# A change to a kernel

A Trainium2 kernel in raw Bass. Each change is traced through the code before it is run; then its result is given, and at the end why.

## The inputs

The reference program's inputs, by name, type and shape:

~~~text
x: float32 [8, 100, 256]
ctx_2048: float32 [8, 1444, 256]
mask_BxSxS2_ff0: float32 [8, 100, 1444]
mask_BxS2_bk0: bool [8, 1444]
L0_xattn_decay: float32 []
L0_xattn_W_in: float32 [256, 256]
L0_xattn_b_in: float32 [256]
L0_xattn_W_out: float32 [256, 256]
L0_xattn_b_out: float32 [256]
L0_xattn_gamma: float32 [256]
L0_xattn_beta: float32 [256]
L0_ffn_gate_weight: float32 [16, 256]
L0_ffn_gate_up_weights: float32 [16, 352, 256]
L0_ffn_down_weights: float32 [16, 256, 176]
L0_ffn_shared_gate_up: float32 [704, 256]
L0_ffn_shared_down: float32 [256, 352]
L1_ffn_gate_weight: float32 [8, 256]
L1_ffn_gate_lora_A: float32 [16, 256]
L1_ffn_gate_lora_B: float32 [8, 16]
L1_ffn_gate_up_proj: float32 [8, 256, 256]
L1_ffn_down_proj: float32 [8, 128, 256]
L1_ffn_gup_lora_A: float32 [8, 16, 256]
L1_ffn_gup_lora_B: float32 [8, 256, 16]
L1_ffn_down_lora_A: float32 [8, 16, 128]
L1_ffn_down_lora_B: float32 [8, 256, 16]
L2_xattn_Wq: float32 [256, 256]
L2_xattn_bq: float32 [256]
L2_xattn_Wk: float32 [256, 256]
L2_xattn_bk: float32 [256]
L2_xattn_Wv: float32 [256, 256]
L2_xattn_bv: float32 [256]
L2_ffn_gate_weight: float32 [32, 256]
L2_ffn_gate_up_proj: float32 [32, 192, 256]
L2_ffn_down_proj: float32 [32, 256, 96]
L2_ffn_similarity: float32 [32, 32]
L3_ffn_Wr: float32 [32, 256]
L3_ffn_U: float32 [32, 256, 16]
L3_ffn_V: float32 [32, 16, 256]
L3_ffn_attr: float32 [32, 32]
L3_ffn_Wa: float32 [1, 32]
~~~

## The kernel

This version passes the check below. Parts that the changes do not touch are left out, as marked.

~~~python
from contextlib import ExitStack
import numpy as np
import concourse.bass as bass
from concourse import mybir
F32 = mybir.dt.float32
F32R = mybir.dt.float32r
BF16 = mybir.dt.bfloat16
U32 = mybir.dt.uint32
U8 = mybir.dt.uint8
ACT = mybir.ActivationFunctionType
ALU = mybir.AluOpType
AX = mybir.AxisListType
B, Q, D, T = 8, 100, 256, 1444
TOK = B * Q
DM = D // 128
HT = TOK // 2
PAST = T - Q
HEADS, HD = 16, 16
SETS, GRP, PAD = 4, 4, 32
VW = HD + 1
LN_EPS = 1e-5
FAR = -1.0e30
FULL = PAST // 128
# ... lines 24 to 29 stand in the diff
class Ffn:
    chunks_before = 0
    def __init__(self, name, norm, experts, top, chunks, shared=0, gated=True):
        self.name, self.E, self.K, self.C, self.shared, self.gated = name, experts, top, chunks, shared, gated
        self.rep = 128 // experts
# ... lines 35 to 38 left out
        self.cols = DM * (2 if gated else 1) * 128
        self.head = 3 - chunks % 2
    def loop(self, eng, step):
        for c in range(self.head):
            step(c, c % 2)
        pairs = (self.C - 1 - self.head) // 2
# ... lines 45 to 48 left out
        step(self.C - 1, (self.C - 1) % 2)
FFN0 = Ffn("l0", "n2", 16, 4, 25, shared=3)
FFN1 = Ffn("l1", "n4", 8, 2, 8)
FFN2 = Ffn("l2", "n6", 32, 8, 24)
FFN3 = Ffn("l3", "n8", 32, 2, 4, gated=False)
# ... lines 54 to 70 left out
class Chain:
    def __init__(self, eng, sem):
        self.eng, self.sem, self.n, self.base = eng, sem, 0, 0
    def add(self, ins):
        ins.then_inc(self.sem, 1)
        self.n += 1
    def wait(self):
        self.eng.wait_ge(self.sem, self.base + self.n)
    def link(self, ins):
        self.add(ins)
        self.wait()
    def enter(self, i, first, per):
        self.base = (i - first) * per
# ... lines 84 to 88 left out
def build(nc, d, out):
    ctx = ExitStack()
    with ctx:
        def sb(name, shape, dt=F32):
            return ctx.enter_context(nc.sbuf_tensor("sb_" + name, shape, dt))
        sems = {}
        def sem(name):
            if name not in sems:
                sems[name] = ctx.enter_context(nc.semaphore(name))
            return sems[name]
# ... lines 99 to 104 stand in the diff
        yT = sb("yT", [128, DM, TOK])
        ident = sb("ident", [128, 128])
        flip = sb("flip", [128, 128])
        identb = sb("identb", [Q, Q], BF16)
# ... lines 109 to 115 left out
        WC = FFN0.cols + D
        wraw = [sb(f"wraw{i}", [128, WC]) for i in range(2)]
        sg = [sb(f"sg{i}", [128, HT]) for i in range(2)]
        hb = [sb(f"hb{i}", [128, HT]) for i in range(2)]
        gate = {0: sb("gate0", [128, DM, 16]), 1: sb("gate1", [128, DM, 8]),
                2: sb("gate2", [128, DM, 32]), 3: sb("gate3", [128, DM, 32])}
        awcol = sb("awcol", [128, 1])
        awmat = sb("awmat", [128, 128])
        simb = sb("simb", [128, 128])
        with ExitStack() as halves:
            def half(name, n):
                return halves.enter_context(nc.sbuf_tensor("sb_" + name, [128, n], F32R))
            whi = [half(f"whi{i}", WC) for i in range(2)]
            wlo = [half(f"wlo{i}", WC) for i in range(2)]
# ... lines 130 to 133 left out
        parts = nc.dram_tensor("parts", (3, B, D, T), BF16).ap()
        merged_w = nc.dram_tensor("merged_w", (FFN1.C, 128, WC), F32).ap()
        def ar(at, n, p=128):
            return arena[0:p, at:at + n]
# ... lines 138 to 174 stand in the diff
        rsum = ar(28530, B, Q)
        v8 = ar(28540, B * 8, Q).rearrange("p (b k) -> p b k", b=B)
        i8 = ar(28610, B * 8, Q).bitcast(U32).rearrange("p (b k) -> p b k", b=B)
# ... lines 178 to 184 left out
        first = ar(6440, B * 16, Q).rearrange("p (b j i) -> p b j i", b=B, j=4)
# ... lines 186 to 195 left out
        pr = [tl(1200 * i, 1200).rearrange("p (c q) -> p c q", c=NCH) for i in range(2)]
        qs = [tl(2400 + 800 * i, 800).bitcast(BF16).rearrange("p (h q) -> p h q", h=HEADS) for i in range(2)]
        xs = [tl(4000 + 768 * i, 768, Q).bitcast(BF16).rearrange("p (h t r) -> p h t r", h=HEADS, t=6) for i in range(2)]
        xr = tl(5536, D, Q).rearrange("p (h r) -> p h r", h=HEADS)
        nm = [tl(5792 + 8 * i, 8, Q).bitcast(BF16) for i in range(2)]
        ot = tl(5808, SETS * Q)
# ... lines 202 to 206 left out
        bias = [ar(11920 + T * i, T, Q) for i in range(2)]
        sc = ar(14808, T, Q)
        pb = [ar(16252, T, Q), ar(27000, T, Q)]
# ... lines 210 to 222 left out
        def v_load(eng, b):
            eng.dma_start(vnat[:, 0:FULL, :], d["ctx"][bass.ds(b, 1), 0:FULL * 128, :]
                          .rearrange("a (c p) d -> p (a c) d", p=128)).then_inc(sem("in_vnat"), 16)
            eng.dma_start(vnat[0:CA, FULL:NCH, :], d["ctx"][bass.ds(b, 1), FULL * 128:T, :]
# ... lines 227 to 236 left out
        def _(sp):
            def load(name, dst, src, **kw):
                sp.dma_start(dst, src, **kw).then_inc(sem(name), 16)
            load("in_x", x[:, :, :], d["x"].rearrange("b q d -> q b d"))
            load("in_const", ident[:, :], d["ident"])
# ... lines 242 to 247 stand in the diff
            load("in_l0w", bout_b, d["b_out"].partition_broadcast(Q))
            load("in_l0w", gam_b, d["gamma"].partition_broadcast(Q))
# ... lines 250 to 266 stand in the diff
            for e in range(8):
                s = slice(16 * e, 16 * e + 16)
                load("in_blk", bblk[s, :, :].rearrange("p c (g n) -> p c g n", g=2)[:, :, :, s],
                     d["gupB"][e].rearrange("r c g f -> r c g f"))
# ... lines 271 to 286 stand in the diff
                        sp.wait_ge(sem("ffn_wl"), 2 * f.base + 2 * c - 2)
                    sp.dma_start(wraw[k][:, 0:f.cols + D], w[bass.ds(c, 1), :, :].rearrange("a p n -> p (a n)"))\
                        .then_inc(sem(f"{f.name}_w{k}"), 16)
                f.loop(sp, step)
            ffn_loads(FFN0, d["l0_w"])
            sp.wait_ge(sem("l1_vfree"), 1)
            v_load(sp, 1)
            with sp.Fori(0, (B - 2) // 2) as i:
                for k in range(2):
                    b = i * 2 + (k + 2)
                    sp.wait_ge(sem("l1_vfree"), b)
                    sp.sem_inc(sem("sp_turns"), 1)
                    v_load(sp, b)
                    for s in range(SETS):
                        sp.wait_ge(sem("l1_sc"), b * (3 * HEADS) + 3 * GRP * (s + 1))
                        sp.sem_inc(sem("sp_turns"), 1)
                        stack_loads(sp, b, k, s)
            sp.wait_ge(sem("merged_out"), 32)
            ffn_loads(FFN1, merged_w)
            def key_loads(name, b, k, masked):
                sp.wait_ge(sem(name + "_sc"), b + 1)
                sp.sem_inc(sem("sp_turns"), 1)
                sp.dma_start(ctT[k][:, :, :], d["ctxT"][bass.ds(b, 1), :, :].rearrange("a (m p) k -> p (a m) k", p=128))\
                    .then_inc(sem(f"{name}_ink{k}"), 16)
                sp.wait_ge(sem(name + "_scfree"), b + 1)
                sp.sem_inc(sem("sp_turns"), 1)
                if masked:
                    sp.dma_start(bias[k], d["mask"][bass.ds(b, 1), :, :].rearrange("a q k -> q (a k)"))\
                        .then_inc(sem(f"{name}_inm{k}"), 16)
                else:
                    sp.dma_start(mk8[k], d["bkmask"][bass.ds(b, 1), :].rearrange("a k -> (a k)").partition_broadcast(Q))\
                        .then_inc(sem(f"{name}_inm{k}"), 16)
            def value_loads(name, b, k):
                sp.wait_ge(sem(name + "_o"), b + 1)
                sp.sem_inc(sem("sp_turns"), 1)
                sp.dma_start(vn2[k][:, 0:FULL, :], d["ctx"][bass.ds(b, 1), 0:FULL * 128, :]
                             .rearrange("a (c p) d -> p (a c) d", p=128)).then_inc(sem(f"{name}_inv{k}"), 16)
                at = FULL * 128
                for j, n in enumerate(CB):
                    sp.dma_start(vn2[k][0:n, FULL + j, :], d["ctx"][bass.ds(b, 1), at:at + n, :]
                                 .rearrange("a p d -> p (a d)")).then_inc(sem(f"{name}_inv{k}"), 16)
                    at += n
            def single_loads(name, masked):
                key_loads(name, 0, 0, masked)
                with sp.Fori(0, B // 2 - 1) as i:
# ... lines 332 to 338 left out
            sp.wait_ge(sem("w_ready"), w_count("l1r"))
            load("in_qkv", wqkv[:, :, :, :], d["wqkvT"].rearrange("w (m p) e -> p w m e", p=128))
            load("in_qkv", bqk[:, :, :], d["bqk"])
            load("in_qkv", bv_b, d["bv"].partition_broadcast(Q))
            single_loads("l2a", True)
            ffn_loads(FFN2, d["l2_w"])
            sp.wait_ge(sem("w_ready"), w_count("l2r"))
            single_loads("l3a", False)
            ffn_loads(FFN3, d["l3_w"])
            for j in range(4):
                sp.wait_ge(sem("l3_x"), j + 1)
                sp.dma_start(out[2 * j:2 * j + 2, :, :].rearrange("b q d -> q b d"), x[:, 2 * j:2 * j + 2, :])\
                    .then_inc(sem("out_done"), 16)
            sp.wait_ge(sem("out_done"), 64)
        @block.gpsimd
        def _(pool):
            ch = Chain(pool, sem("pool_own"))
            def wait_register(name, value):
                pool.wait_ge(sem(name), value)
                pool.sem_inc(sem("pool_turns"), 1)
            pool.memset(mhalf[:, :], -0.5).then_inc(sem("mhalf_set"), 1)
# ... lines 360 to 366 stand in the diff
            ch.link(pool.memset(farb[:, :], 0.0))
            pool.affine_select(out=farb[:, :], in_=farb[:, :], pattern=[[-1, Q]], compare_op=ALU.is_ge, fill=FAR,
                               base=0, channel_multiplier=1).then_inc(sem("far_ready"), 1)
            def norm(name):
                pool.wait_ge(sem("stat"), NORMS.index(name) + 1)
                ch.link(pool.tensor_scalar(rstd[:, :], mv[:, :, 1], LN_EPS, None, ALU.add))
# ... lines 373 to 375 left out
            def low_halves(f, n):
                for m in range(DM):
                    pool.wait_ge(sem("xhi"), DM * n + m + 1)
                    pool.tensor_tensor(xlo[:, m, :], xnT[:, m, :], xhi[:, m, :], ALU.subtract).then_inc(sem("xlo"), 1)
                def step(c, k):
                    for part, (a, z) in enumerate(((0, f.cols), (f.cols, f.cols + D))):
                        wait_register("ffn_wh", 2 * f.base + 2 * c + (part + 1))
                        pool.tensor_tensor(wlo[k][:, a:z], wraw[k][:, a:z], whi[k][:, a:z], ALU.subtract)\
                            .then_inc(sem("ffn_wl"), 1)
                f.loop(pool, step)
            def prepare_queries(b, k, step):
# ... lines 387 to 391 left out
                elif step == 1:
                    ins = pool.tensor_tensor(xr, src, xs[k][:, :, 0, :], ALU.subtract)
                elif step == 2:
                    ins = pool.tensor_copy(xs[k][:, :, 3:5, :], xr.unsqueeze(2).broadcast_to([Q, HEADS, 2, HD]))
                else:
                    ins = pool.tensor_tensor(xs[k][:, :, 5, :], xr, xs[k][:, :, 3, :], ALU.subtract)
                ins.then_inc(sem("l1_xs"), 1)
                wait_register("l1_xs", b * 4 + (step + 1))
            def copy_values(b, k, c):
# ... lines 401 to 407 left out
                if c == NCH - 1:
                    pool.wait_ge(sem("l1_vaug"), b * NCH + NCH)
                    pool.sem_inc(sem("l1_vfree"), 1)
            def masks(b, nk, k=None):
                for h in range(HEADS):
                    wait_register("l1_exp", (b * HEADS + h) * 4 + 8)
                    tail = pr[h % 2][0:CA, FULL:NCH, :]
                    pool.affine_select(out=tail, in_=tail, pattern=[[-CA, 2], [1, Q]], compare_op=ALU.is_ge, fill=0.0,
                                       base=PAST - FULL * 128, channel_multiplier=-1).then_inc(sem("l1_masked"), 1)
                    if nk is not None and h < NCH:
# ... lines 418 to 429 stand in the diff
                pool.wait_ge(sem("value_ones"), k + 1)
            norm("n3")
            pool.wait_ge(sem("xn"), xn_count("n3"))
# ... lines 433 to 445 left out
            low_halves(FFN1, 1)
# ... lines 447 to 451 left out
            with pool.Fori(0, B // 2) as i:
                b = i * 2
                stage_queries("l2a", yT, b, 0)
                stage_queries("l2a", yT, b + 1, 1)
# ... lines 456 to 458 left out
            pool.wait_ge(sem("xnT"), xnT_count("n7"))
            with pool.Fori(0, B // 2) as i:
                b = i * 2
                stage_queries("l3a", xnT, b, 0)
                stage_queries("l3a", xnT, b + 1, 1)
            norm("n8")
            low_halves(FFN3, 3)
        @block.scalar
        def _(act):
            ch = Chain(act, sem("act_own"))
# ... lines 469 to 485 stand in the diff
                        act.wait_ge(sem("tr"), tr_count(name, 4 * (j + 1)))
                        act.activation(dst[:, m, j * HT:(j + 1) * HT], ps[:, 2 * j + m, 0:HT], ACT.Copy)\
                            .then_inc(sem("xnT"), 1)
            def router(r, f):
                act.wait_ge(sem("r_shift"), ROUTERS.index(r) + 1)
                act.activation(rp[:, 0:B * f.E], rp[:, 0:B * f.E], ACT.Exp).then_inc(sem("r_exp"), 1)
                for j in range(2):
                    act.wait_ge(sem("r_wT"), ROUTERS.index(r) * B + 4 * (j + 1))
                    act.activation(Wb[:, j * HT:(j + 1) * HT], ps[:, 5 + j, 0:HT], ACT.Copy)\
                        .then_inc(sem("w_ready"), 1)
            def weights_high(f, c, k, part):
                a, z = ((0, f.cols), (f.cols, f.cols + D))[part]
                if part == 0:
                    act.wait_ge(sem(f"{f.name}_w{k}"), 16 * (c // 2 + 1) if isinstance(c, int) else c[1])
                c = c[0] if isinstance(c, tuple) else c
                if not isinstance(c, int) or c >= 2:
                    act.wait_ge(sem(f.name + ("_gu_done", "_down_done")[part]), 2 * c - 2)
                act.activation(whi[k][:, a:z], wraw[k][:, a:z], ACT.Copy).then_inc(sem("ffn_wh"), 1)
            def tokens_high(f):
                for m in range(DM):
                    act.wait_ge(sem("xnT"), xnT_count(f.norm))
                    act.activation(xhi[:, m, :], xnT[:, m, :], ACT.Copy).then_inc(sem("xhi"), 1)
                for part in range(2):
                    weights_high(f, 0, 0, part)
            def ffn(f):
                nm = f.name
                def high(c, hf):
# ... lines 513 to 515 left out
                    act.activation(hhi[hf][:, :], hb[hf][:, :], ACT.Copy).then_inc(sem("ffn_hh"), 1)
# ... lines 517 to 529 left out
                pairs = (f.C - 1 - f.head) // 2
# ... lines 531 to 534 left out
                        step(c + 1, 1 - f.head % 2, i * 16 + 16 * ((f.head + 2) // 2 + 1))
                step(f.C - 1, (f.C - 1) % 2, None)
                high(f.C - 1, 1)
                for m in range(DM):
# ... lines 539 to 544 stand in the diff
            act.wait_ge(sem("w_ready"), w_count("l0"))
            for n in range(3):
                act.wait_ge(sem(f"parts_out{n}"), 16 * ((DM * B + 2 - n) // 3))
            v_load(act, 0)
# ... lines 549 to 553 left out
            def query_copy(b, k, n):
                act.wait_ge(sem("l1_qtr"), b * 2 + (n + 1))
                act.activation(qs[k][0:96, 8 * n:8 * n + 8, :],
                               ps[0:96, 7, :].bitcast(BF16)[:, 0:8 * Q].rearrange("p (h q) -> p h q", h=8), ACT.Copy)\
                    .then_inc(sem("bank7"), 1)
            def max_copy(b, k, s):
                act.wait_ge(sem("l1_mtr"), b * SETS + (s + 1))
                act.activation(qs[k][96:97, GRP * s:GRP * s + GRP, :],
                               ps[96:97, 7, 0:GRP * Q].rearrange("p (h q) -> p h q", h=GRP), ACT.Copy).then_inc(sem("bank7"), 1)
            def sums_copies(b):
                act.wait_ge(sem("l1_pv"), b * HEADS + (HEADS + 2))
                for g in range(GRP):
                    act.activation(ot[32 * g:32 * g + VW, :], ps[32 * g:32 * g + VW, 6, 0:SETS * Q], ACT.Copy).then_inc(sem("l1_ot"), 1)
            def exps(b, h):
                n = b * HEADS + h
                act.wait_ge(sem("l1_pv"), n + 1)
                for j in range(3):
                    act.wait_ge(sem("l1_sc"), n * 3 + (j + 1 + 6 * HEADS))
                    for c0, c1, rows in (((0, 4, 128),), ((4, 8, 128),), ((8, 10, 128), (10, 12, CA)))[j]:
                        act.activation(pr[h % 2][0:rows, c0:c1, :],
                                       ps[0:rows, 3 + j, (c0 - 4 * j) * Q:(c1 - 4 * j) * Q].rearrange("p (c q) -> p c q", q=Q),
                                       ACT.Exp, scale=HD ** -0.5).then_inc(sem("l1_exp"), 1)
# ... lines 576 to 600 left out
            router("l1r", FFN1)
            ffn(FFN1)
            transposed("n5")
            def single(name):
                act.sem_inc(sem(name + "_pt"), 3)
                def body(b, k):
                    act.wait_ge(sem(name + "_max"), b + 1)
                    act.activation(pb[k], sc, ACT.Exp, bias=nmx, accum_out=ssum).then_inc(sem(name + "_exp"), 1)
                    for j in range(3):
                        act.wait_ge(sem(name + "_ptr"), b * 3 + (j + 1))
                        if j < 2:
                            act.activation(ptt[:, 4 * j:4 * j + 4, :],
                                           ps[:, 3 + j, 0:4 * Q].rearrange("p (c q) -> p c q", c=4), ACT.Copy)\
                                .then_inc(sem(name + "_pt"), 1)
                        else:
                            ch.add(act.activation(ptt[:, 8:10, :],
                                                  ps[:, 5, 0:2 * Q].rearrange("p (c q) -> p c q", c=2), ACT.Copy))
                            ch.add(act.activation(ptt[0:CB[0], 10, :], ps[0:CB[0], 5, 2 * Q:3 * Q], ACT.Copy))
                            act.activation(ptt[0:CB[1], 11, :], ps[0:CB[1], 5, 3 * Q:4 * Q], ACT.Copy)\
                                .then_inc(sem(name + "_pt"), 1)
                with act.Fori(0, B // 2) as i:
                    b = i * 2
                    ch.enter(i, 0, 4)
                    body(b, 0)
                    body(b + 1, 1)
                    ch.leave(B // 2, 4)
# ... lines 627 to 634 left out
            tokens_high(FFN3)
            router("l3r", FFN3)
            ffn(FFN3)
        @block.tensor
# ... lines 639 to 647 stand in the diff
                    pe.wait_ge(sem("merged"), 2 * (c - 1))
                k = 2 + 2 * (c % 2)
                for m in range(DM):
                    last = mm(ps[:, k, m * 256:m * 256 + 256], agup[:, m * 128:m * 128 + 128], bblk[:, c, :], True, True)
                last = mm(ps[:, k + 1, 0:D], adn[:, c, :], bdn, True, True)
                last.then_inc(sem("lora"), 1)
            for m in range(DM):
                last = mm(ps[:, 6, m * 8:m * 8 + 8], glA[:, m * 128:m * 128 + 128], glB, True, True)
            last.then_inc(sem("lora_gate"), 1)
            pe.wait_ge(sem("wkv_ready"), 1)
            pe.wait_ge(sem("in_l0w"), 96)
            for e in range(DM):
                for m in range(DM):
                    last = mm(ps[:, 7, e * B:(e + 1) * B], winT[:, m, e * 128:e * 128 + 128], wkv[:, m, :], m == 0, m == DM - 1)
            last.then_inc(sem("s1_done"), 1)
            pe.wait_ge(sem("s1_ready"), 2)
            for b in range(B):
                for m in range(DM):
                    last = mm(ps[0:Q, b // 2, (b % 2) * D:(b % 2) * D + D], s1r[:, m, b, :], woutT[:, m, :], m == 0, m == DM - 1)
            last.then_inc(sem("summed"), 1)
            def transposes(name):
                for b in range(B):
                    pe.wait_ge(sem("xn"), xn_count(name, b + 1))
                    for m in range(DM):
                        last = pe.transpose(ps[:, 2 * (b // 4) + m, (b % 4) * Q:(b % 4) * Q + Q],
                                            xn[:, b, m * 128:m * 128 + 128], ident[0:Q, 0:Q])
                    last.then_inc(sem("tr"), 1)
            def router(name, r, f, n):
                pe.wait_ge(sem("xnT"), xnT_count(name))
                for b in range(B):
                    for m in range(DM):
                        last = mm(ps[0:Q, 4, b * f.E:(b + 1) * f.E], xnT[:, m, b * Q:(b + 1) * Q], gate[n][:, m, :], m == 0, m == DM - 1)
                last.then_inc(sem("r_logits"), 1)
                if r == "l2r":
                    pe.wait_ge(sem("l2r_onehot"), 1)
                    for b in range(B):
                        last = pe.transpose(ps[:, 5 + b // 4, (b % 4) * Q:(b % 4) * Q + Q],
                                            oh[:, b * 256 + 128:b * 256 + 256], ident[0:Q, 0:Q])
# ... lines 686 to 694 left out
            def ffn(f):
# ... lines 696 to 712 left out
                def down(c, k, hf, first):
# ... lines 714 to 716 left out
                    for m in range(DM):
                        at = f.cols + m * 128
                        last = products(ps[:, 4 + 2 * m + hf, 0:HT], whi[k], wlo[k], at, at + 128, hhi[hf][:, :], hlo[hf][:, :],
                                        first, True, skip_group_check=True)
# ... lines 721 to 760 left out
            def skip_turns(turn, n):
                pe.wait_ge(sem("bank7"), turn)
                pe.sem_inc(sem("bank7"), n)
            def a_head(b, k, h):
# ... lines 765 to 770 left out
                for j, a in enumerate(A0):
                    pe.wait_ge(sem("l1_amax"), b * (3 * HEADS) + (3 * h + j + 1))
# ... lines 773 to 831 left out
            pe.sem_inc(sem("l1_pv"), 2)
            pe.sem_inc(sem("l1_sc"), 6 * HEADS)
# ... lines 834 to 855 left out
            pe.wait_ge(sem("xnT"), xnT_count("n5"))
# ... lines 857 to 872 left out
            def single(name, new):
# ... lines 874 to 906 left out
                pe.sem_inc(sem(name + "_sc"), 2)
                pe.sem_inc(sem(name + "_o"), 2)
# ... lines 909 to 925 left out
            pe.wait_ge(sem("xnT"), xnT_count("n7"))
            single("l3a", False)
            transposes("n8")
            router("n8", "l3r", FFN3, 3)
            pe.wait_ge(sem("w_ready"), w_count("l3r"))
            for hf in range(2):
                last = mm(ps[:, 1 + 2 * hf, 0:HT], awmat[:, :], Wb[:, hf * HT:(hf + 1) * HT], True, True)
            last.then_inc(sem("l3_gate"), 1)
            ffn(FFN3)
        @block.vector
        def _(dve):
            ch = Chain(dve, sem("dve_own"))
# ... lines 938 to 978 stand in the diff
                ch.wait()
                for b in range(B):
                    last = dve.bn_aggr(mv[:, b, :], stat[:, b, :])
# ... lines 982 to 984 left out
                dve.wait_ge(sem("rstd"), NORMS.index(name) + 1)
            def norm(name, src=x):
                stats(name, src)
# ... lines 988 to 1001 stand in the diff
                add(dve.tensor_tensor(xn[:, 2 * j:2 * j + 2, :], xn[:, 2 * j:2 * j + 2, :], ps[0:Q, j, :].rearrange("q (b d) -> q b d", b=2), ALU.add))
            ch.wait()
            link(dve.tensor_tensor(xn[:, :, :], xn[:, :, :], bc(bout_b.unsqueeze(1), [Q, B, D]), ALU.add))
            norm("n1", xn)
            dve.wait_ge(sem("xn"), xn_count("n1"))
            link(dve.tensor_tensor(xn[:, :, :], xn[:, :, :], bc(gam_b.unsqueeze(1), [Q, B, D]), ALU.mult))
            link(dve.tensor_tensor(x[:, :, :], x[:, :, :], xn[:, :, :], ALU.add))
            link(dve.tensor_tensor(x[:, :, :], x[:, :, :], bc(bet_b.unsqueeze(1), [Q, B, D]), ALU.add))
            def router(r, f):
# ... lines 1011 to 1015 left out
                link(dve.tensor_reduce(rmx, v3(rl), AX.X, ALU.max))
                dve.tensor_tensor(v3(rp), v3(rl), bc(rmx.unsqueeze(2), [Q, B, E]), ALU.subtract).then_inc(sem("r_shift"), 1)
                dve.wait_ge(sem("r_exp"), ROUTERS.index(r) + 1)
                link(dve.tensor_reduce(rsum, v3(rp), AX.X, ALU.add))
                link(dve.reciprocal(rsum, rsum))
                link(dve.tensor_tensor(v3(rp), v3(rp), bc(rsum.unsqueeze(2), [Q, B, E]), ALU.mult))
# ... lines 1022 to 1024 left out
                ch.wait()
                for b in range(B):
                    add(dve.max_index(i8[:, b, :], v8[:, b, :], src[:, b, :]))
                ch.wait()
# ... lines 1029 to 1033 left out
                if r != "l2r":
                    link(ins)
                    link(dve.tensor_reduce(v3(rsel), o.rearrange("q b k e -> q b e k"), AX.X, ALU.add))
                    link(dve.tensor_tensor(w, v3(rp), v3(rsel), ALU.mult))
# ... lines 1038 to 1043 left out
                else:
# ... lines 1045 to 1052 left out
                    ch.wait()
# ... lines 1054 to 1057 left out
                    ch.wait()
# ... lines 1059 to 1062 left out
                    ch.wait()
# ... lines 1064 to 1081 left out
                if r == "l3r":
# ... lines 1083 to 1086 left out
                    ch.wait()
            def ffn(f):
                nm = f.name
                def unit(c, hf, weighted):
                    if f.gated:
                        dve.wait_ge(sem("ffn_silu"), 2 * f.base + 2 * c + (hf + 1))
                        if weighted:
                            link(dve.tensor_tensor(sg[hf][:, :], sg[hf][:, :], Wb[:, hf * HT:(hf + 1) * HT], ALU.mult))
# ... lines 1095 to 1100 left out
                    dve.tensor_tensor(hb[hf][:, :], a, o, ALU.mult).then_inc(sem(nm + "_h"), 1)
                def low(c, hf):
                    dve.wait_ge(sem("ffn_hh"), 2 * f.base + 2 * c + (hf + 1))
                    dve.tensor_tensor(hlo[hf][:, :], hb[hf][:, :], hhi[hf][:, :], ALU.subtract).then_inc(sem("ffn_hl"), 1)
# ... lines 1105 to 1110 left out
                head = f.C if f.C <= 4 else 3
                for c in range(head):
                    step(c, c >= f.shared)
                if head < f.C:
                    with dve.Fori(head, f.C, 1) as c:
                        ch.enter(c, head, 2)
                        step(c, True)
                        ch.leave(f.C - head, 2)
                low(f.C - 1, 1)
                dve.wait_ge(sem(nm + "_down_done"), 2 * f.C)
                for m in range(DM):
                    dve.tensor_copy(yT[:, m, HT:TOK], ps[:, 5 + 2 * m, 0:HT]).then_inc(sem("ffn_yT"), 1)
                for j in range(4):
                    dve.wait_ge(sem("ffn_back"), 4 * f.index + j + 1)
                    o = ps[0:Q, j, :].rearrange("q (b d) -> q b d", b=2)
                    ins = dve.tensor_tensor(x[:, 2 * j:2 * j + 2, :], x[:, 2 * j:2 * j + 2, :], o, ALU.add)
                    if nm == "l3":
                        ins.then_inc(sem("l3_x"), 1)
                    else:
# ... lines 1130 to 1135 stand in the diff
            ffn(FFN0)
            norm("n3")
            def l1_o(b):
# ... lines 1139 to 1141 left out
                link(dve.tensor_tensor(att[:, :, :], o[:, :, 0:HD], bc(den[:, :].unsqueeze(2), [Q, HEADS, HD]), ALU.mult))
                dve.sem_inc(sem("bank7"), 1)
                xb = x[:, bass.ds(b, 1), :].rearrange("q a d -> q (a d)")
                add(dve.tensor_tensor(xb, xb, att[:, :, :].rearrange("q h v -> q (h v)"), ALU.add))
            def l1_a(b, k):
                for h in range(HEADS):
# ... lines 1148 to 1150 left out
                    for j in range(3):
                        dve.wait_ge(sem("l1_a"), b * (3 * HEADS) + (3 * h + j + 1))
                        dve.tensor_reduce(mx[:, h % GRP, j:j + 1], ps[0:Q, j, 0:AW], AX.X, ALU.max).then_inc(sem("l1_amax"), 1)
                    if h % GRP == GRP - 1:
                        dve.wait_ge(sem("l1_amax"), b * (3 * HEADS) + (3 * h + 6))
                        dve.tensor_reduce(nm[k][:, GRP * s:GRP * s + GRP], mx[:, :, :], AX.X, ALU.max, negate=True)\
# ... lines 1157 to 1160 left out
            with dve.Fori(1, B // 2) as i:
                ch.enter(i, 1, 6)
# ... lines 1163 to 1166 left out
                ch.leave(B // 2 - 1, 6)
            l1_o(B - 1)
            ch.wait()
            norm("n4")
            router("l1r", FFN1)
            ffn(FFN1)
# ... lines 1173 to 1181 left out
            def single(name, masked):
                def front(b, k, n):
# ... lines 1184 to 1190 left out
                    dve.scalar_tensor_tensor(sc, flat, D ** -0.5, bias[k], ALU.mult, ALU.add).then_inc(sem(name + "_scfree"), 1)
                    dve.wait_ge(sem(name + "_scfree"), b + 3)
                    dve.tensor_reduce(nmx, sc, AX.X, ALU.max, negate=True).then_inc(sem(name + "_max"), 1)
                def middle(b, k):
# ... lines 1195 to 1198 left out
                    dve.tensor_scalar(pb[k], pb[k], rsm, None, ALU.mult).then_inc(sem(name + "_p"), 1)
                def end(b):
# ... lines 1201 to 1203 left out
                dve.sem_inc(sem(name + "_scfree"), 2)
                dve.sem_inc(sem(name + "_ofree"), 1)
# ... lines 1206 to 1296 left out
~~~

## The check

Each version is built for the chip and then run in the instruction-level simulator with its race detector on. The run must end, and the outputs must be finite and agree with the reference within bounds. A version can fail by a data race, a semaphore race, a deadlock, NaN or inf, wrong values, a read of memory that it has not written, or a refusal by the build. The simulator fills memory that was never written with NaN and refuses most reads of bytes that still belong to an earlier tile.

## Change 1, to the kernel above

~~~diff
--- before.py
+++ after.py
@@ -24,6 +24,9 @@
 NCH = 12
 CA = (T - FULL * 128) // 2
 CB = (PAST - FULL * 128, Q)
+UNITS = DM * B
+RING = 11
+EARLY = 10
 LAG = 3
 AW = T // 3 + 1
 A0 = (0, T // 3, T - AW)
@@ -99,6 +102,8 @@
         x = sb("x", [Q, B, D])
         xn = sb("xn", [Q, B, D])
         xnT = sb("xnT", [128, DM, TOK])
+        with nc.sbuf_tensor("sb_l0w", [128, 2 * DM * D], F32) as l0w:
+            pass
         xhi = sb("xhi", [128, DM, TOK], F32R)
         with nc.sbuf_tensor("sb_xlo", [128, DM, TOK], F32R) as xlo:
             pass
@@ -138,37 +143,34 @@
         def tl(at, n, p=128):
             return tail[0:p, at:at + n]
         ps = ctx.enter_context(nc.psum_tensor("ps", [128, 8, 512], F32))
-        ct = [ar(1444 * i, T) for i in range(3)]
-        part = [ar(4332 + 2166 * i, 2166).bitcast(BF16).rearrange("p (t k) -> p t k", t=3) for i in range(3)]
-        rest = [ar(10830 + 1444 * i, T) for i in range(2)]
-        crow = ar(13718, T)
-        krow = ar(15162, T)
-        orow = ar(16606, T)
-        prod = ar(18050, T)
-        dk = ar(19850, 2)
-        csum = ar(19840, 2)
-        wkv = ar(19850, DM * B).rearrange("p (m b) -> p m b", m=DM)
-        s1 = ar(19870, DM * B).rearrange("p (m b) -> p m b", m=DM)
-        s1r = ar(19900, DM * B * Q).rearrange("p (m b q) -> p m b q", m=DM, b=B)
-        winT = ar(21600, DM * D).rearrange("p (m e) -> p m e", m=DM)
-        woutT = ar(22200, DM * D).rearrange("p (m e) -> p m e", m=DM)
-        bin_c = ar(22800, DM)
-        bout_b = ar(22810, D, Q)
-        gam_b = ar(23070, D, Q)
-        bet_b = ar(23330, D, Q)
-        ones1 = ar(23600, 128)
-        agup = ar(23800, D)
-        bblk = ar(24060, 2048).rearrange("p (c n) -> p c n", c=FFN1.C)
-        adn = ar(26110, 1024).rearrange("p (c n) -> p c n", c=FFN1.C)
-        bdn = ar(27140, D)
-        glA = ar(27400, D, 16)
-        glB = ar(27660, 8, 16)
-        sim1 = ar(27700, 32, 32)
-        attr_r = ar(27740, 32)
-        wa_b = ar(27780, 32)
-        aw_t = ar(27820, 32)
+        ct = [ar(T * i, T) for i in range(RING)]
+        part = [ar(22100 + 2166 * i, 2166).bitcast(BF16).rearrange("p (t k) -> p t k", t=3) for i in range(3)]
+        rest = [ar(28600 + T * i, T) for i in range(2)]
+        crow = tl(4096, T)
+        orow, krow = ct[RING - 2:]
+        prod = xnT[:, :, :].rearrange("p m t -> p (m t)")[:, 0:T]
+        csum = ar(31500, 2)
+        dk = ar(31510, 2)
+        wkv = ar(31520, DM * B).rearrange("p (m b) -> p m b", m=DM)
+        s1 = ar(31540, DM * B).rearrange("p (m b) -> p m b", m=DM)
+        bin_c = ar(31560, DM)
+        bout_b = ar(31600, D, Q)
+        gam_b = ar(31860, D, Q)
+        bet_b = ar(32120, D, Q)
+        s1r = yT[:, :, :].rearrange("p m (b q) -> p m b q", b=B)
+        winT = l0w[:, 0:DM * D].rearrange("p (m e) -> p m e", m=DM)
+        woutT = l0w[:, DM * D:2 * DM * D].rearrange("p (m e) -> p m e", m=DM)
+        agup = ar(15900, D)
+        bblk = ar(16160, 2048).rearrange("p (c n) -> p c n", c=FFN1.C)
+        adn = ar(18210, 1024).rearrange("p (c n) -> p c n", c=FFN1.C)
+        bdn = ar(19240, D)
+        glA = ar(19500, D, 16)
+        glB = ar(19760, 8, 16)
+        attr_r = ar(19840, 32)
+        wa_b = ar(19880, 32)
+        aw_t = ar(19920, 32)
         mgu = tl(0, FFN1.C * FFN1.cols).rearrange("p (c n) -> p c n", c=FFN1.C)
-        mdn = ar(30400, FFN1.C * D).rearrange("p (c n) -> p c n", c=FFN1.C)
+        mdn = ar(20000, FFN1.C * D).rearrange("p (c n) -> p c n", c=FFN1.C)
         rl = ar(28000, B * 32, Q)
         rp = ar(28260, B * 32, Q)
         rmx = ar(28520, B, Q)
@@ -242,6 +244,10 @@
             load("in_const", flip[:, :], d["flip"])
             load("in_const", iota[:, :], d["iota"].partition_broadcast(Q))
             load("in_decay", dk[:, 0:1], d["decay"].partition_broadcast(128))
+            def ct_load(u):
+                sp.dma_start(ct[u % RING], d["ctxT"][u // DM, (u % DM) * 128:(u % DM) * 128 + 128, :]).then_inc(sem(f"in_ct{u % RING}"), 16)
+            for u in range(RING - 2):
+                ct_load(u)
             load("in_l0w", winT, d["winT"].rearrange("(m p) e -> p m e", p=128))
             load("in_l0w", woutT, d["woutT"].rearrange("(m p) e -> p m e", p=128))
             load("in_l0w", bin_c, d["b_in"])
@@ -250,17 +256,12 @@
             load("in_l0w", bet_b, d["beta"].partition_broadcast(Q))
             for n in range(4):
                 load("in_gate", gate[n][:, :, :], d[f"gate{n}T"].rearrange("(m p) e -> p m e", p=128))
-            def ct_load(u):
-                sp.dma_start(ct[u % 3], d["ctxT"][u // DM, (u % DM) * 128:(u % DM) * 128 + 128, :]).then_inc(sem(f"in_ct{u % 3}"), 16)
-            for u in range(3):
-                ct_load(u)
             load("in_lora", mgu[:, :, :], d["l1_gu"].rearrange("c p n -> p c n"))
             load("in_lora", mdn[:, :, :], d["l1_dn"].rearrange("c p n -> p c n"))
             load("in_lora", agup, d["gupA"])
             load("in_lora", bdn, d["dnB"])
             load("in_lora", glA, d["glA"])
             load("in_lora", glB, d["glB"])
-            load("in_lora", sim1, d["sim"])
             load("in_lora", attr_r, d["attr"])
             load("in_lora", wa_b, d["Wa"].partition_broadcast(128))
             sp.wait_ge(sem("zeroed"), 4)
@@ -271,16 +272,21 @@
                 load("in_blk", adn[s, :, s], d["dnA"][e])
             for j in range(4):
                 load("in_blk", simb[32 * j:32 * j + 32, 32 * j:32 * j + 32], d["sim"])
-            for u in range(DM * B):
+            for u in range(RING - 2, RING):
+                if u == RING - 2:
+                    sp.wait_ge(sem("crow_ready"), 1)
+                ct_load(u)
+            for u in range(UNITS):
+                if u + RING < UNITS:
+                    sp.wait_ge(sem("rest_done"), u + 1)
+                    ct_load(u + RING)
+                if u == 8:
+                    sp.wait_ge(sem("merged"), 2 * FFN1.C)
+                    sp.dma_start(merged_w[:, :, 0:FFN1.cols].rearrange("c p n -> p c n"), mgu).then_inc(sem("merged_out"), 16)
+                    sp.dma_start(merged_w[:, :, FFN1.cols:WC].rearrange("c p n -> p c n"), mdn).then_inc(sem("merged_out"), 16)
                 sp.wait_ge(sem("kl_done"), u + 1)
                 sp.dma_start(parts[:, u // DM, (u % DM) * 128:(u % DM) * 128 + 128, :].rearrange("t p k -> p t k"), part[u % 3])\
                     .then_inc(sem(f"parts_out{u % 3}"), 16)
-                if u + 3 < DM * B:
-                    sp.wait_ge(sem("rest_done"), u + 1)
-                    ct_load(u + 3)
-            sp.wait_ge(sem("merged"), 2 * FFN1.C)
-            sp.dma_start(merged_w[:, :, 0:FFN1.cols].rearrange("c p n -> p c n"), mgu).then_inc(sem("merged_out"), 16)
-            sp.dma_start(merged_w[:, :, FFN1.cols:WC].rearrange("c p n -> p c n"), mdn).then_inc(sem("merged_out"), 16)
             def ffn_loads(f, w):
                 def step(c, k):
                     if not isinstance(c, int) or c >= 2:
@@ -360,7 +366,6 @@
             pool.memset(bblk[:, :, :], 0.0).then_inc(sem("zeroed"), 1)
             pool.memset(adn[:, :, :], 0.0).then_inc(sem("zeroed"), 1)
             pool.memset(simb[:, :], 0.0).then_inc(sem("zeroed"), 1)
-            pool.memset(ones1, 1.0).then_inc(sem("zeroed"), 1)
             pool.memset(ot, 0.0).then_inc(sem("zeroed"), 1)
             pool.wait_ge(sem("in_const"), 48)
             ch.link(pool.tensor_copy(identb[:, :], ident[0:Q, 0:Q]))
@@ -418,12 +423,16 @@
                         copy_values(b + 1, nk, h)
                     if k is not None and h >= NCH:
                         prepare_queries(b + 2, k, h - NCH)
-            for u in range(DM * B):
+            def lowest(u):
                 pool.wait_ge(sem("km_done"), u + 1)
                 pool.tensor_tensor(part[u % 3][:, 2, :], rest[u % 2], part[u % 3][:, 1, :], ALU.subtract).then_inc(sem("kl_done"), 1)
             norm("n0")
+            for u in range(EARLY):
+                lowest(u)
             norm("n1")
             norm("n2")
+            for u in range(EARLY, UNITS):
+                lowest(u)
             low_halves(FFN0, 0)
             for k in range(2):
                 pool.memset(vaug[k][:, :, :, HD], 1.0).then_inc(sem("value_ones"), 1)
@@ -469,17 +478,17 @@
             act.wait_ge(sem("in_decay"), 16)
             act.activation(dk[:, 1:2], dk[:, 0:1], ACT.Sigmoid).then_inc(sem("decayed"), 1)
             act.sem_inc(sem("l1_exp"), 4)
-            for u in range(DM * B + 1):
-                if u < DM * B:
-                    act.wait_ge(sem(f"in_ct{u % 3}"), 16 * (u // 3 + 1))
-                    if u >= 3:
-                        act.wait_ge(sem(f"parts_out{u % 3}"), 16 * (u // 3))
-                    act.activation(part[u % 3][:, 0, :], ct[u % 3], ACT.Copy).then_inc(sem("kh_done"), 1)
-                if u:
-                    act.wait_ge(sem("rest_done"), u)
-                    act.activation(part[(u - 1) % 3][:, 1, :], rest[(u - 1) % 2], ACT.Copy).then_inc(sem("km_done"), 1)
-            act.wait_ge(sem("aw_dot"), 1)
-            act.activation(awcol[:, :], aw_t[:, 0:1], ACT.Sigmoid).then_inc(sem("aw_sig"), 1)
+            def high_parts(first, end):
+                for u in range(first, end + 1):
+                    if u < end:
+                        act.wait_ge(sem(f"in_ct{u % RING}"), 16 * (u // RING + 1))
+                        if u >= 3:
+                            act.wait_ge(sem(f"parts_out{u % 3}"), 16 * (u // 3))
+                        act.activation(part[u % 3][:, 0, :], ct[u % RING], ACT.Copy).then_inc(sem("kh_done"), 1)
+                    if u > first:
+                        act.wait_ge(sem("rest_done"), u)
+                        act.activation(part[(u - 1) % 3][:, 1, :], rest[(u - 1) % 2], ACT.Copy).then_inc(sem("km_done"), 1)
+            high_parts(0, EARLY)
             def transposed(name, dst=xnT):
                 for j in range(2):
                     for m in range(DM):
@@ -539,6 +548,9 @@
                     act.wait_ge(sem(f.name + "_down_done"), 2 * f.C)
                     act.activation(yT[:, m, 0:HT], ps[:, 4 + 2 * m, 0:HT], ACT.Copy).then_inc(sem("ffn_yT"), 1)
             transposed("n2")
+            high_parts(EARLY, UNITS)
+            act.wait_ge(sem("aw_dot"), 1)
+            act.activation(awcol[:, :], aw_t[:, 0:1], ACT.Sigmoid).then_inc(sem("aw_sig"), 1)
             act.wait_ge(sem("merged_out"), 32)
             tokens_high(FFN0)
             router("l0", FFN0)
@@ -639,9 +651,9 @@
         def _(pe):
             def mm(o, l, r, start, stop, **kw):
                 return pe.matmul(o, l, r, start=start, stop=stop, **kw)
-            pe.wait_ge(sem("zeroed"), 5)
+            pe.wait_ge(sem("zeroed"), 4)
             pe.wait_ge(sem("in_const"), 48)
-            pe.wait_ge(sem("in_lora"), 9 * 16)
+            pe.wait_ge(sem("in_lora"), 8 * 16)
             pe.wait_ge(sem("in_blk"), 20 * 16)
             for c in range(FFN1.C):
                 if c >= 2:
@@ -938,41 +950,6 @@
             link, add = ch.link, ch.add
             def bc(ap, shape):
                 return ap.broadcast_to(shape)
-            dve.sem_inc(sem("l1_amax"), 3)
-            dve.wait_ge(sem("decayed"), 1)
-            link(dve.memset(orow, 1.0))
-            link(dve.tensor_scalar(krow, orow, dk[:, 1:2], None, ALU.mult))
-            link(dve.tensor_tensor_scan(crow[:, ::-1], krow, orow, 0.0, ALU.mult, ALU.add))
-            link(dve.tensor_reduce(csum[:, 0:1], crow, AX.X, ALU.add))
-            for u in range(DM * B):
-                dve.wait_ge(sem(f"in_ct{u % 3}"), 16 * (u // 3 + 1))
-                add(dve.tensor_tensor_reduce(out=prod, in0=ct[u % 3], in1=crow, scale=1.0 / T, scalar=0.0, op0=ALU.mult, op1=ALU.add,
-                                             accum_out=wkv[:, u % DM, u // DM:u // DM + 1]))
-                dve.wait_ge(sem("kh_done"), u + 1)
-                if u >= 2:
-                    dve.wait_ge(sem("kl_done"), u - 1)
-                ch.wait()
-                dve.tensor_tensor(rest[u % 2], ct[u % 3], part[u % 3][:, 0, :], ALU.subtract).then_inc(sem("rest_done"), 1)
-            dve.engine_nop().then_inc(sem("wkv_ready"), 1)
-            dve.wait_ge(sem("in_lora"), 9 * 16)
-            link(dve.tensor_tensor(aw_t, attr_r, wa_b, ALU.mult))
-            dve.tensor_reduce(aw_t[:, 0:1], aw_t, AX.X, ALU.add).then_inc(sem("aw_dot"), 1)
-            for c in range(FFN1.C):
-                dve.wait_ge(sem("lora"), c + 1)
-                k = 2 + 2 * (c % 2)
-                dve.scalar_tensor_tensor(mgu[:, c, :], ps[:, k, :], 2.0, mgu[:, c, :], ALU.mult, ALU.add).then_inc(sem("merged"), 1)
-                dve.scalar_tensor_tensor(mdn[:, c, :], ps[:, k + 1, 0:D], 2.0, mdn[:, c, :], ALU.mult, ALU.add).then_inc(sem("merged"), 1)
-            dve.wait_ge(sem("lora_gate"), 1)
-            dve.wait_ge(sem("in_gate"), 64)
-            add(dve.scalar_tensor_tensor(gate[1][:, :, :], ps[:, 6, 0:16].rearrange("p (m e) -> p m e", m=DM), 2.0, gate[1][:, :, :], ALU.mult, ALU.add))
-            dve.wait_ge(sem("in_blk"), 20 * 16)
-            add(dve.tensor_scalar(awmat[:, :], ident[:, :], -1.0, 1.0, ALU.mult, ALU.add))
-            ch.wait()
-            link(dve.tensor_tensor(simb[:, :], simb[:, :], awmat[:, :], ALU.mult))
-            link(dve.tensor_tensor(simb[:, :], simb[:, :], ident[:, :], ALU.add))
-            dve.wait_ge(sem("aw_sig"), 1)
-            link(dve.memset(awmat[:, :], 0.2 / FFN3.rep))
-            link(dve.tensor_scalar(awmat[:, :], awmat[:, :], awcol[:, :], None, ALU.mult))
             def stats(name, src):
                 for b in range(B):
                     add(dve.bn_stats(stat[:, b, :], src[:, b, :]))
@@ -988,14 +965,46 @@
                 for b in range(B):
                     dve.tensor_scalar(xn[:, b, :], src[:, b, :], mv[:, b, 0:1], rstd[:, b:b + 1], ALU.subtract, ALU.mult)\
                         .then_inc(sem("xn"), 1)
+            dve.sem_inc(sem("l1_amax"), 3)
+            dve.wait_ge(sem("decayed"), 1)
+            link(dve.memset(orow, 1.0))
+            link(dve.tensor_scalar(krow, orow, dk[:, 1:2], None, ALU.mult))
+            dve.tensor_tensor_scan(crow[:, ::-1], krow, orow, 0.0, ALU.mult, ALU.add).then_inc(sem("crow_ready"), 1)
+            dve.wait_ge(sem("crow_ready"), 1)
+            link(dve.tensor_reduce(csum[:, 0:1], crow, AX.X, ALU.add))
+            def split(u):
+                dve.wait_ge(sem("kh_done"), u + 1)
+                if u >= 2:
+                    dve.wait_ge(sem("kl_done"), u - 1)
+                dve.tensor_tensor(rest[u % 2], ct[u % RING], part[u % 3][:, 0, :], ALU.subtract).then_inc(sem("rest_done"), 1)
             dve.wait_ge(sem("in_x"), 16)
             norm("n0")
+            for u in range(UNITS):
+                dve.wait_ge(sem(f"in_ct{u % RING}"), 16 * (u // RING + 1))
+                link(dve.tensor_tensor_reduce(out=prod, in0=ct[u % RING], in1=crow, scale=1.0 / T, scalar=0.0, op0=ALU.mult, op1=ALU.add,
+                                              accum_out=wkv[:, u % DM, u // DM:u // DM + 1]))
+                if u % 2:
+                    split(u // 2)
+            dve.engine_nop().then_inc(sem("wkv_ready"), 1)
+            dve.wait_ge(sem("in_lora"), 8 * 16)
+            link(dve.tensor_tensor(aw_t, attr_r, wa_b, ALU.mult))
+            dve.tensor_reduce(aw_t[:, 0:1], aw_t, AX.X, ALU.add).then_inc(sem("aw_dot"), 1)
+            for c in range(FFN1.C):
+                dve.wait_ge(sem("lora"), c + 1)
+                k = 2 + 2 * (c % 2)
+                dve.scalar_tensor_tensor(mgu[:, c, :], ps[:, k, :], 2.0, mgu[:, c, :], ALU.mult, ALU.add).then_inc(sem("merged"), 1)
+                dve.scalar_tensor_tensor(mdn[:, c, :], ps[:, k + 1, 0:D], 2.0, mdn[:, c, :], ALU.mult, ALU.add).then_inc(sem("merged"), 1)
+            dve.wait_ge(sem("lora_gate"), 1)
+            dve.wait_ge(sem("in_gate"), 64)
+            add(dve.scalar_tensor_tensor(gate[1][:, :, :], ps[:, 6, 0:16].rearrange("p (m e) -> p m e", m=DM), 2.0, gate[1][:, :, :], ALU.mult, ALU.add))
             dve.wait_ge(sem("s1_done"), 1)
             for m in range(DM):
                 link(dve.tensor_scalar(csum[:, 1:2], csum[:, 0:1], bin_c[:, m:m + 1], 1.0 / T, ALU.mult, ALU.mult))
                 link(dve.tensor_scalar(s1[:, m, :], ps[:, 7, m * B:(m + 1) * B], csum[:, 1:2], None, ALU.add))
             for m in range(DM):
                 dve.tensor_copy(s1r[:, m, :, :], bc(s1[:, m, :].unsqueeze(2), [128, B, Q])).then_inc(sem("s1_ready"), 1)
+            for u in range(UNITS // 2, EARLY):
+                split(u)
             dve.wait_ge(sem("summed"), 1)
             dve.wait_ge(sem("xn"), xn_count("n0"))
             for j in range(4):
@@ -1130,6 +1139,16 @@
                         add(ins)
                 ch.wait()
             norm("n2")
+            for u in range(EARLY, UNITS):
+                split(u)
+            dve.wait_ge(sem("in_blk"), 20 * 16)
+            add(dve.tensor_scalar(awmat[:, :], ident[:, :], -1.0, 1.0, ALU.mult, ALU.add))
+            ch.wait()
+            link(dve.tensor_tensor(simb[:, :], simb[:, :], awmat[:, :], ALU.mult))
+            link(dve.tensor_tensor(simb[:, :], simb[:, :], ident[:, :], ALU.add))
+            dve.wait_ge(sem("aw_sig"), 1)
+            link(dve.memset(awmat[:, :], 0.2 / FFN3.rep))
+            link(dve.tensor_scalar(awmat[:, :], awmat[:, :], awcol[:, :], None, ALU.mult))
             for n in range(3):
                 dve.wait_ge(sem(f"parts_out{n}"), 16 * ((DM * B + 2 - n) // 3))
             router("l0", FFN0)
~~~

### Trace

1. Hunks in order.
   - Constants `UNITS`=16, `RING`=11, `EARLY`=10.
   - `l0w` [128, 1024] is allocated and released just before `xhi`.
   - The layer-0 arena layout is rebuilt. `ct` becomes an 11-slot ring, `crow` moves to `tail`, `orow`/`krow` become `ct[9]`/`ct[10]`, `prod` moves into `xnT`, `s1r` into `yT`, `winT`/`woutT` into `l0w`. `ones1` and `sim1` go.
   - SP: nine early `ct_load`s, eight `in_lora` loads, two loads after `crow_ready`, and a new unit loop with the `merged_out` stores at u == 8.
   - Pool: one memset fewer, `lowest` split 10/6 around norms n1 and n2.
   - ACT: `high_parts` split around `transposed("n2")`, with the `aw_sig` activation later.
   - PE: waits of 4 and 8*16.
   - DVE: norm n0 before the units, reductions interleaved with `split(u // 2)`, later splits after `s1_ready` and after n2, and the `simb`/`awmat` work last.

2. Arena spans, in words: `ct` 0..15884, `agup` 15900..16156, `bblk` 16160..18208, `adn` 18210..19234, `bdn` 19240..19496, `glA` 19500..19756, `glB` to 19768, `attr_r` 19840..19872, `wa_b` 19880..19912, `aw_t` 19920..19952, `mdn` 20000..22048, `part` 22100..28598, `rest` 28600..31488, `csum` 31500, `dk` 31510, `wkv` 31520..31536, `s1` 31540..31556, `bin_c` 31560, `bout_b` 31600..31856, `gam_b` 31860..32116, `bet_b` 32120..32376. Nothing overlaps, and the end lies below the old `mdn` end, 32448. In `tail`, `mgu` is 0..4096, `crow` 4096..5540, `ot` 5808..6208, so these are disjoint too.

3. Does `l0w` collide with `xhi`, whose place it appears to share? `xhi` is first written by `tokens_high(FFN0)`, after `transposed("n2")`. PE reads of `winT` and `woutT` end at `summed`, which DVE waits for before n2. Writes to `l0w` are covered by PE's `in_l0w` 96 (six loads times 16). The same chain covers `s1r` in `yT` and the `xlo` that appears to share it, since `low_halves(FFN0, 0)` waits `xhi`. Closed.

4. `prod` covers flat words 0..1443 of `xnT` (1600 words). The only early `xnT` writer is ACT in `transposed("n2")`, behind `tr`, behind `xn` of n2, which DVE issues after every reduction was linked. n0 and n1 have no transpose in the visible ACT code. Closed.

5. Can `ct_load(9)` overwrite `orow` while it is in use? The scan reads both rows and increments `crow_ready` on completion. SP waits `crow_ready` 1 before loads 9 and 10. The memset and the `krow` product are linked before the scan. DVE itself waits `crow_ready` before reducing `crow`; the Trainium skill's Vector engine page says the pipeline drain does not make a same-engine read after write safe, and this wait covers it. Slots 9 and 10 receive no second load, because reloads are units 11..15 in slots 0..4.

6. Ring reuse. SP at u=0 waits `rest_done` 1, then loads unit 11 into slot 0. `split(0)` runs at reduction 1, after reduction 0 was linked and after `kh_done` 1, so all three readers of slot 0 are done. At u=4 `rest_done` 5 comes from `split(4)` at reduction 9, which frees slot 4 for unit 15. Waits for units 11..15 are `16 * 2` = 32. Both DVE and ACT passed their 16 waits before the reload, so two loads never share one semaphore in flight.

7. Is the ring a deadlock? Reduction 11 needs load 11, which needs `rest_done` 1, from reduction 1. Reduction 15 needs load 15: `rest_done` 5 from reduction 9, and SP must first pass `kl_done` 4. `split(3)`, ACT `km` 3 and pool `lowest(3)` supply that. Pool's preceding `norm("n0")` waits `stat` 1, and DVE runs norm n0 before the units, so it is met.

8. SP at u=8 waits `merged` 16 before storing unit 8. DVE must leave its loop with `split(7)`: `kh_done` 8 and `kl_done` 6. ACT unit 7 waits `parts_out1` 32 (units 1 and 4), issued at SP u=4. ACT units 8 and 9 wait for units 5 and 6, also issued before u=8. DVE then merges; PE needs `in_blk` 320 (16 + 4 loads), `in_lora` 128 (8 loads) and `zeroed` 4 (`bblk`, `adn`, `simb`, `ot`), none behind the u=8 wait. No cycle.

9. `split(8)` and `split(9)` follow `s1_ready`. The last needs `kh_done` 10 and `kl_done` 8, both reachable. Pool `lowest(9)` needs `km_done` 10, which ACT gives at step u=10 of `high_parts(0, 10)` after `rest_done` 10. Pool then reaches `norm("n1")`, for which DVE's stats come after those splits. Met.

10. Second batch: `high_parts(10, 16)` skips `km` at u=10, since unit 9 was done by the first call, and ends with `km` 15 at u=16. ACT unit 10 waits `parts_out1` 48 (unit 7). Unit 12 waits 64 on slot 0 (unit 9), whose `kl_done` 10 precedes n1. Unit 13 waits unit 10, whose `lowest` follows n2 on pool. ACT starts this only after `transposed("n2")`; that needs PE and n2's `xn`, while DVE's splits come after n2. No reverse wait. Final `parts_out` totals are 96, 80, 80, which match.

11. `rest[u % 2]`: `split(u)` waits `kl_done` u-1, so pool has read unit u-2 and, through `km_done`, ACT has too. `part[u % 3]` is rewritten after `parts_out` of u-3; the later `km` and `lowest` follow that same `kh`. Closed. Only one `parts` store is in flight per semaphore by the same wait.

12. PSUM: merging reads banks 2..5 and gate bank 6. PE writes banks 0..3 for `summed` only after `s1_ready` 2, which DVE issues after merging. `s1_done` bank 7 is read after its wait. No new bank pair overlaps.

13. Moved `simb`/`awmat`: `aw_dot` is issued early, ACT's sigmoid follows `high_parts(10, 16)`, and DVE's `aw_sig` wait follows `split(15)`, so no cycle. `ident` is ordered through PE's `in_const` wait and `lora`. The visible reader of `awmat` is the layer-3 gate; any `simb` reader is in left-out lines, which do not name it in print.

14. Router scratch at 28000..28674 lies over `part[2]` and `rest[0]`. DVE waits all three `parts_out` totals before `router("l0", FFN0)`, so ACT, pool and the DMAs are finished; `ct` under `first` is covered as well. `v_load` on ACT waits for the same stores and `w_ready`. The halves' address is in left-out lines, but `tokens_high(FFN0)` follows `merged_out` 32 and n2, past the last `crow` read.

15. Remaining unseen points are any use of `ones1` or `sim1` in left-out lines and arena names defined there; nothing printed uses either. `wkv_ready` sits on an `engine_nop` after linked reductions, so PE sees complete sums. No fault was found. The riskiest access is the reload of `ct[u % RING]`, closed by `sp.wait_ge(sem("rest_done"), u + 1)`, with the u == 8 `merged` wait next, closed by step 8. The forecast is a pass.

Verdict before the run: it passes the check (chance of passing: 85 in 100).

### Result

The version passed the check.

## Why change 1 passed

A near version failed with a semaphore race:

~~~text
SemaphoreRace: Activation (I-1654) waits for semaphore $103 in_ct0 >= 16, which can be met by SP (I-57) (incremented it to 16) and also by SP (I-65) (incremented it to 80): on hardware the wait may pass after either.
~~~

From that version to this one:

~~~diff
--- before.py
+++ after.py
@@ -246,5 +246,5 @@
             load("in_decay", dk[:, 0:1], d["decay"].partition_broadcast(128))
             def ct_load(u):
-                sp.dma_start(ct[u % RING], d["ctxT"][u // DM, (u % DM) * 128:(u % DM) * 128 + 128, :]).then_inc(sem(f"in_ct{u % 2}"), 16)
+                sp.dma_start(ct[u % RING], d["ctxT"][u // DM, (u % DM) * 128:(u % DM) * 128 + 128, :]).then_inc(sem(f"in_ct{u % RING}"), 16)
             for u in range(RING - 2):
                 ct_load(u)
@@ -482,5 +482,5 @@
                 for u in range(first, end + 1):
                     if u < end:
-                        act.wait_ge(sem(f"in_ct{u % 2}"), 16 * (u // 2 + 1))
+                        act.wait_ge(sem(f"in_ct{u % RING}"), 16 * (u // RING + 1))
                         if u >= 3:
                             act.wait_ge(sem(f"parts_out{u % 3}"), 16 * (u // 3))
@@ -981,5 +981,5 @@
             norm("n0")
             for u in range(UNITS):
-                dve.wait_ge(sem(f"in_ct{u % 2}"), 16 * (u // 2 + 1))
+                dve.wait_ge(sem(f"in_ct{u % RING}"), 16 * (u // RING + 1))
                 link(dve.tensor_tensor_reduce(out=prod, in0=ct[u % RING], in1=crow, scale=1.0 / T, scalar=0.0, op0=ALU.mult, op1=ALU.add,
                                               accum_out=wkv[:, u % DM, u // DM:u // DM + 1]))
~~~

The change could most easily break at the ring fill. `for u in range(RING - 2): ct_load(u)` issues nine loads with no wait between them. The line that keeps this right is `.then_inc(sem(f"in_ct{u % RING}"), 16)`, which gives each slot its own semaphore. The first round waits for 16. Units 11 to 15 wait for 32, and their loads are issued only after `sp.wait_ge(sem("rest_done"), u + 1)`, by which point ACT and DVE have both passed the slot's wait for 16.

In the near version the ring still had eleven slots, but the semaphores alternated by `u % 2`. Units 0, 2, 4, 6 and 8 all added to `in_ct0`: 16, 32, 48, 64, 80. The message names the increments to 16 and to 80. Those match the loads of units 0 and 8, with Activation waiting for 16 at unit 0.

The rule comes from the message (a wait for at least a count races with an increment it did not count, when that increment can fill the count in place of one that the wait counted and is ordered neither after the wait nor after the increments that the wait counted) and from the Trainium skill's DMA page. That page says early engine completions of a later DMA can fill the count of an earlier one, and asks for one semaphore per in-flight slot. On a chip ACT could therefore read a slot that has only partly landed (not run).

The trace in hindsight. Step 6 decided it: it derived that each reload follows both readers' first waits, so "two loads never share one semaphore in flight". Recounted, the reloads are units 11 to 15 in slots 0 to 4, with waits of 32.

The pass also fits steps 7 to 10. The wait for `merged` 16 at u == 8 closes no cycle, and the `parts_out` totals are 96, 80 and 80.

Step 13 on readers of `simb`, step 14 on the address of the halves and step 15 on `ones1` and `sim1` rested partly on left-out lines. The pass settles for the checker that none of these fails. Physical sharing of `l0w` with `xhi` in step 3 stays an inference.

To carry over. When a DMA prefetch ring is deepened, count the loads issued before the first consumer wait. Check that the semaphore index changes with the slot, and that each reload follows every reader's wait for that slot's earlier load.
